# A change to a kernel

A Trainium2 kernel in raw Bass. Each change is traced through the code before it is run; then its result is given, and at the end why.

## The inputs

From the reference program:

~~~python
kernel_name = 'mk_metaformer_d2_conv_nhwc256_r4_c0e1d2'
~~~

The reference program's inputs, by name, type and shape:

~~~text
x: float32 [32, 16, 16, 64]
L0_conv_w1: float32 [3, 3, 64, 64]
L0_conv_b1: float32 [64]
L0_conv_w2: float32 [3, 3, 64, 64]
L0_conv_b2: float32 [64]
L0_ffn_router_w: float32 [8, 64]
L0_ffn_w1: float32 [8, 64, 64]
L0_ffn_b1: float32 [8, 64]
L0_ffn_w2: float32 [8, 64, 64]
L0_ffn_b2: float32 [8, 64]
L1_conv_Wd: float32 [8, 64, 64]
L1_conv_Wc: float32 [64, 512]
L1_conv_bc: float32 [64]
L1_ffn_Wr: float32 [64, 8]
L1_ffn_br: float32 [8]
L1_ffn_W1: float32 [8, 64, 64]
L1_ffn_b1: float32 [8, 64]
L1_ffn_g1: float32 [8, 64]
L1_ffn_be1: float32 [8, 64]
L1_ffn_m1: float32 [8, 64]
L1_ffn_v1: float32 [8, 64]
L1_ffn_W2: float32 [8, 64, 64]
L1_ffn_b2: float32 [8, 64]
L1_ffn_g2: float32 [8, 64]
L1_ffn_be2: float32 [8, 64]
L1_ffn_m2: float32 [8, 64]
L1_ffn_v2: float32 [8, 64]
L1_ffn_Wo: float32 [8, 64, 64]
L1_ffn_bo: float32 [8, 64]
~~~

## The kernel

This version passes the check below. Parts that the changes do not touch are left out, as marked.

~~~python
from contextlib import ExitStack
import concourse.bass as bass
from concourse import mybir
ALU = mybir.AluOpType
ACT = mybir.ActivationFunctionType
AX = mybir.AxisListType
F32 = mybir.dt.float32
F32R = mybir.dt.float32r
P = 128
B, H, W, C = 32, 16, 16, 64
E = 8
T = 4
NP = B // 2
KP = E // 2
# ... lines 15 to 17 left out
NG = 4
GP = NP // NG
# ... lines 20 to 23 left out
EPS_C, EPS_T, EPS_BN = 1e-6, 1e-5, 1e-3
ROUNDS = 3
DIRECTIONS = [(0, -1), (1, -1), (1, 0), (1, 1), (0, 1), (-1, 1), (-1, 0), (-1, -1)]
VECS = ["L0_ffn_b1", "L1_ffn_b1", "L1_ffn_g1", "L1_ffn_be1", "L1_ffn_m1", "L1_ffn_v1",
        "L1_ffn_b2", "L1_ffn_g2", "L1_ffn_be2", "L1_ffn_m2", "L1_ffn_v2"]
ROW = {name: KP * n for n, name in enumerate(VECS)}
ROW_GB1 = KP * len(VECS)
ROW_GB2 = ROW_GB1 + 1
ROW_BC = ROW_GB1 + 2
ROW_ROUTER = ROW_GB1 + 4
NROWS = ROW_ROUTER + E
def wait(eng, sem, value):
    if isinstance(value, int) and value <= 0:
        return
    eng.wait_ge(sem, value)
def rep(ap, axis, n):
    shape = list(ap.shape)
    shape[axis] = n
    return ap.broadcast_to(shape)
def metaformer_kernel(nc, a, out):
    ctx = ExitStack()
    with ctx:
        def sb(name, shape, dt=F32):
            return ctx.enter_context(nc.sbuf_tensor(name, shape, dt))
# ... lines 48 to 51 left out
        bank = [ctx.enter_context(nc.psum_tensor(f"bank{i}", [P, 512], F32)) for i in range(8)]
        x = sb("x", [P, NP, T * C])
        xn = sb("xn", [P, NP, T * C])
# ... lines 55 to 61 stand in the diff
        sel_f = sb("sel_f", [P, KP, P])
        sel = sb("sel", [P, KP, P], F32R)
        rank = sb("rank", [P, E])
        neg_half = sb("neg_half", [P, 16])
        pos_half = sb("pos_half", [P, 16])
# ... lines 67 to 75 stand in the diff
        b2rows = sb("b2rows", [P, C])
        router = sb("router", [P, 2, E], F32R)
        wd = sb("wd", [P, 4, C])
        wc = sb("wc", [C, 8, C])
        wdT = sb("wdT", [C, 8, 2, C])
        wcT = sb("wcT", [C, 8, C])
        vconv = sb("vconv", [P, 8, 2, C], F32R)
        f1f = sb("f1f", [P, E * C])
        f1s = sb("f1s", [P, 2, E * C], F32R)
        f2 = sb("f2", [P, KP, P])
# ... lines 86 to 89 left out
        bn1 = sb("bn1", [P, 2, KP])
        bn2 = sb("bn2", [P, 3, KP])
        bn_t = sb("bn_t", [P, 4, KP])
# ... lines 93 to 101 left out
        sumsq = sb("sumsq", [P, NP])
        xT = sb("xT", [P, 2, GP * P])
# ... lines 104 to 119 stand in the diff
        hl = sb("hl", [P, T2, 2, C], F32R)
# ... lines 121 to 130 left out
        cw = sb("cw", [P, T2, E])
# ... lines 132 to 148 stand in the diff
        S = sem
        x_in = [S(f"x_in{g}") for g in range(NG)]
# ... lines 151 to 164 stand in the diff
            S("m_" + n) for n in ("X", "xs", "L", "route", "C", "cs", "cb", "z", "act", "sc", "l2", "y", "yT", "yo", "res"))
        c_st, c_mv, c_ve, c_rs, c_xc, c_xn, c_hi, c_lo, c_X, c_xp, c_cv, c_cvs, c_bk, c_r1, c_r2 = (
            S("c_" + n) for n in ("st", "mv", "ve", "rs", "xc", "xn", "hi", "lo", "X", "xp", "cv", "cvs", "bk", "r1", "r2"))
# ... lines 168 to 172 left out
        x_dram = a["x"].rearrange("b h w c -> (b h w c)").rearrange("(i p n) -> p i n", p=P, n=T * C)
        o_dram = out.rearrange("b h w c -> (b h w c)").rearrange("(i p n) -> p i n", p=P, n=T * C)
        def blk(t, b):
# ... lines 176 to 191 stand in the diff
            for half in range(2):
                s = slice(C * half, C * (half + 1))
                sp.dma_start(vec_rows[ROW_GB1:ROW_GB1 + 1, s], a["L0_conv_b1"].rearrange("(a c) -> a c", a=1)).then_inc(w_vec, 16)
                sp.dma_start(vec_rows[ROW_GB2:ROW_GB2 + 1, s], a["L0_conv_b2"].rearrange("(a c) -> a c", a=1)).then_inc(w_vec, 16)
                sp.dma_start(vec_rows[ROW_ROUTER:NROWS, s], a["L0_ffn_router_w"]).then_inc(w_vec, 16)
# ... lines 197 to 210 left out
            sp.dma_start(wr[:, :], a["L1_ffn_Wr"]).then_inc(w_ffn, 16)
            sp.dma_start(br[:, :], rep(a["L1_ffn_br"].rearrange("(a e) -> a e", a=1), 0, P)).then_inc(w_ffn, 16)
            for b in range(NB):
                for q in range(2):
                    sp.wait_ge(f_res, 2 * b + q + 1)
# ... lines 216 to 222 stand in the diff
            g.memset(neg_half[:, :], -0.5).then_inc(consts, 1)
            g.memset(pos_half[:, :], 0.5).then_inc(consts, 1)
# ... lines 225 to 238 stand in the diff
            g.memset(same_img[:, :], 0.0).then_inc(consts, 1)
            for e in range(E):
                g.memset(rank[:, e:e + 1], float(E - e)).then_inc(consts, 1)
            pool.wait_ge(consts, 18)
            g.memset(same_img[0:C, 0:C], 1.0).then_inc(consts, 1)
            pool.wait_ge(consts, 19)
            g.memset(same_img[C:P, C:P], 1.0).then_inc(consts, 1)
            pool.wait_ge(consts, 20)
            def fill(tile, value, base, pattern):
# ... lines 248 to 256 stand in the diff
                    n += 1
            for base in (0, -E):
# ... lines 259 to 265 stand in the diff
                g.tensor_scalar(veps[:, :], mv2[:, gr % 2, :, 1], EPS_C, None, ALU.add).then_inc(a_veps, 1)
# ... lines 267 to 270 left out
            for gr in range(NG):
# ... lines 272 to 275 left out
                wait(pool, a_sqj, GP * (gr - 1))
                g.tensor_tensor(xcc[gr % 2][:, :, :], xn[:, GP * gr:GP * (gr + 1), :],
# ... lines 278 to 286 stand in the diff
                g.tensor_scalar(veps[:, 0:T2], mv[:, 0:T2, 1], eps, None, ALU.add).then_inc(s_ve, 1)
# ... lines 288 to 320 left out
            for g_ in range(2, NM + 1):
# ... lines 322 to 324 left out
                if g_ - 1 >= LAG:
                    wait(pool, d_acc, g_ - 1 - LAG)
                    g.tensor_tensor(fsum[:, :, :], fsum[:, :, :], xnc[:, (g_ - 1) % 2, T2:2 * T2], ALU.add).then_inc(d_acc, 1)
            pool.wait_ge(r_dve, R_CTAB)
            for b in range(NB):
                ct = rep(ctab[:, :].rearrange("p (o n) -> p o n", o=1), 1, 2)
                g.tensor_tensor(x[:, 2 * b:2 * b + 2, :], x[:, 2 * b:2 * b + 2, :], ct, ALU.add).then_inc(r_add, 1)
# ... lines 332 to 344 stand in the diff
                last.then_inc(s_st, 1)
                dve.wait_ge(s_st, b + 1)
                for t in range(n):
                    last = v.bn_aggr(mv[:, t, :], stats[:, t, :])
# ... lines 349 to 355 stand in the diff
                wait(dve, a_mv, gr)
# ... lines 357 to 370 left out
            def tok_mult(gr):
# ... lines 372 to 380 left out
                v.tensor_scalar(rmean[:, gr % 2, :], rsum[:, :], 1.0 / M, None, ALU.mult).then_inc(a_rmean, 1)
            def cov(gr):
                dve.wait_ge(a_trace, gr + 1)
                gs = slice(GP * gr, GP * (gr + 1))
                v.reciprocal(rtrace[:, gs], bank[6][:, gs]).then_inc(a_rtr, 1)
# ... lines 386 to 406 stand in the diff
            tok_mult(0)
# ... lines 408 to 412 left out
            tok_stats(3)
# ... lines 414 to 501 stand in the diff
                src = blk(x, b)
                token_stats(b, lambda t: src[:, t, :], T2, m_st, m_mv)
                dve.wait_ge(m_mv, b + 1)
                v.tensor_tensor(xc[:, :, :], src, over(mv[:, 0:T2, 0], T2), ALU.subtract).then_inc(m_xc, 1)
# ... lines 506 to 514 left out
            def route(b, part=None):
# ... lines 516 to 518 left out
                def step(ins):
# ... lines 520 to 613 left out
            def mix_stats(g_):
# ... lines 615 to 621 left out
                for b, s0 in mix_parts(g_):
                    src = blk(x, b)
# ... lines 624 to 704 left out
            for b in range(NB):
                for n in range(8):
# ... lines 707 to 711 left out
                    v.scalar_tensor_tensor(out=scaled[:, n % 2, :], in0=bank[2 + n % 2][:, :], scalar=bn2[:, 2, k:k + 1],
                                           in1=wspread[:, k, :], op0=ALU.max, op1=ALU.mult).then_inc(f_h2, 1)
# ... lines 714 to 716 left out
            ffn_add(NB - 1, 1)
# ... lines 718 to 723 stand in the diff
                    if gr or i:
                        act_e.wait_ge(a_sqj, GP * gr + i)
                    last = s.activation(sqj[:, :], xcc[gr % 2][:, i, :], ACT.Square, accum_out=sumsq[:, GP * gr + i:GP * gr + i + 1])
                    last.then_inc(a_sqj, 1)
                for c in range(2):
# ... lines 729 to 744 stand in the diff
            def evac_x(b, q):
                act_e.wait_ge(m_X, 2 * b + q + 1)
                s.activation(xs[:, b % 2, CH * q:CH * (q + 1)], bank[6 + q][:, :], ACT.Copy).then_inc(m_xs, 1)
            def hi(b, u, s_xn, s_hi, free):
                act_e.wait_ge(s_xn, b + 1)
# ... lines 750 to 804 left out
            def mix_pad(b, q):
# ... lines 806 to 808 left out
                src = bank[6 + q][:, :].rearrange("p (t i r w) -> p i r w t", t=T, i=2, r=H)
# ... lines 810 to 839 left out
            def evac_f(b, q):
                act_e.wait_ge(f_l3, KP * (2 * b + q + 1))
                wait(act_e, f_yo, 2 * b + q - 1)
                s.activation(yTs[:, q, :], bank[4 + q][:, 0:2 * P], ACT.Copy).then_inc(f_yT, 1)
            for b in range(NB):
                for n in range(8):
                    N, k = 8 * b + n, n % KP
# ... lines 847 to 853 stand in the diff
                        evac_f(b - 1, 1)
                    if n == 6:
                        evac_f(b, 0)
            evac_f(NB - 1, 1)
# ... lines 858 to 871 stand in the diff
                for c in range(2):
                    for i in range(GP):
# ... lines 874 to 880 left out
                wait(pe, a_A, gr - 1)
                for i in range(GP):
                    cs_ = slice(P * i, P * (i + 1))
                    for c in range(2):
# ... lines 885 to 968 stand in the diff
                    last = t.transpose(bank[6 + q][:, P * j:P * (j + 1)],
                                       hl[:, T * q + j, :, :].rearrange("p s c -> p (s c)").bitcast(F32), ident[:, :])
# ... lines 971 to 1007 left out
            def back(yt, s_yT, s_yo, b, q):
                pe.wait_ge(s_yT, 2 * b + q + 1)
                o = bank[4 + q][:, 2 * P:4 * P].rearrange("p (h j c) -> p j h c", h=2, j=2)
# ... lines 1011 to 1028 stand in the diff
                moe_c(b, 0)
                moe_c(b, 1)
# ... lines 1031 to 1063 left out
            def mix_conv(b, q):
# ... lines 1065 to 1067 left out
                for d, (dx, dy) in enumerate(DIRECTIONS):
                    src = xp[:, 2 * q:2 * q + 2, 1 - dy:1 - dy + H, 1 - dx:1 - dx + W]
# ... lines 1070 to 1111 left out
            last.then_inc(r_pe, 1)
            pe.wait_ge(r_dve, R_W)
# ... lines 1114 to 1120 stand in the diff
            last.then_inc(r_pe, 1)
            pe.wait_ge(r_dve, R_U8)
# ... lines 1123 to 1125 left out
            for k in range(KP):
                for j in range(T):
                    src = wrep[:, j, 2 * k:2 * k + 2, :].rearrange("p e c -> p (e c)")
# ... lines 1129 to 1140 left out
            def ffn2(N):
                b, n = divmod(N, 8)
                k = n % KP
                pe.wait_ge(f_h1, N + 1)
# ... lines 1145 to 1151 stand in the diff
                q, k = n // KP, n % KP
# ... lines 1153 to 1199 left out
~~~

## The check

Each version is built for the chip and then run in the instruction-level simulator with its race detector on. The run must end, and the outputs must be finite and agree with the reference within bounds. A version can fail by a data race, a semaphore race, a deadlock, NaN or inf, wrong values, a read of memory that it has not written, or a refusal by the build. The simulator fills memory that was never written with NaN and refuses most reads of bytes that still belong to an earlier tile. The race detector takes semaphore waits and drains, with what follows from them, as order. Queue order serves between TensorE's matmuls and transposes, except in the row-tile case below; on another engine it does not order a compute instruction's write after an earlier compute instruction's read, whatever the distance. It also counts as data races, when nothing orders them, two engines on one PSUM bank and 32-partition quadrant, reads included; two matmuls from different row tiles of one tiling mode into one bank and quadrant; and two Pool instructions in which different Q7 cores both read or both write the same 16 partitions, the cores being counted from each operand's start partition. A wait on an engine's compute instruction covers its earlier compute instructions. Most reads of SBUF or PSUM bytes last written under another tensor's name are refused, padding included.

## Change 1, to the kernel above

~~~diff
--- before.py
+++ after.py
@@ -55,7 +55,7 @@
         gate = sb("gate", [P, NP, C])
         xs_ffn = sb("xs_ffn", [P, NB, T2 * P], F32R)
         ident = sb("ident", [P, P])
-        ident15 = sb("ident15", [P, P])
+        two_ident15 = sb("two_ident15", [P, C])
         same_img = sb("same_img", [P, P])
         two_ident = sb("two_ident", [P, C])
         half_mean = sb("half_mean", [P, P])
@@ -67,9 +67,9 @@
         eps_vec = sb("eps_vec", [P, 2 * T2])
         vec_rows = sb("vec_rows", [NROWS, P])
         cols = sb("cols", [P, NROWS])
-        gw1 = sb("gw1", [P, P])
-        gw2 = sb("gw2", [P, P])
-        half_gb2 = sb("half_gb2", [P, 1])
+        gw1 = sb("gw1", [C, C])
+        gw2 = sb("gw2", [C, C])
+        half_gb2 = sb("half_gb2", [C, 1])
         w1f = sb("w1f", [P, E * C])
         w1s = sb("w1s", [P, 2, E * C], F32R)
         w2 = sb("w2", [P, KP, C])
@@ -104,16 +104,17 @@
         rtrace = sb("rtrace", [P, NP])
         trm = sb("trm", [P, NP])
         root = sb("root", [P, NP])
-        Am = sb("Am", [P, NP, P])
-        Ym = sb("Ym", [P, NP, P])
-        Zm = sb("Zm", [P, NP, P])
-        Tm = sb("Tm", [P, NP, P])
-        A15 = Tm
+        Ac = sb("Ac", [P, NP, C])
+        YZ = sb("YZ", [P, NP, 2, C])
+        Zd = sb("Zd", [P, NP, P])
+        Td = sb("Td", [P, NP, P])
         u_sum = sb("u_sum", [P, NP])
-        zu = sb("zu", [P, NP])
-        ycol = sb("ycol", [P, 3, NP])
-        g1 = sb("g1", [P, NP])
-        g2 = sb("g2", [P, 2, NP])
+        u_own = sb("u_own", [P, NP, 2])
+        z_own = sb("z_own", [P, NP, 2])
+        yv = sb("yv", [C, 4, NP, 2])
+        g1 = sb("g1", [C, NP * 2])
+        g2 = sb("g2", [C, NP, 2])
+        gsig = sb("gsig", [P, NP])
         gspread = sb("gspread", [P, NP, C])
         xc = sb("xc", [P, T2, C])
         xnb = sb("xnb", [P, 2, T2, C])
@@ -132,17 +133,17 @@
         chl = sb("chl", [P, T2, P // E, E], F32R)
         xp = sb("xp", [P, 4, PADH, PADW], F32R)
         cvs = sb("cvs", [P, 2, CH])
-        xcn = Zm[:, 0:NP // 2, :].rearrange("p i (u c) -> p (i u) c", c=C)
-        xnc = Ym[:, :, :].rearrange("p (v i) (t c) -> p v (i t) c", v=2, c=C)
+        xcn = Zd[:, 0:NP // 2, :].rearrange("p i (u c) -> p (i u) c", c=C)
+        xnc = YZ[:, :, :, :].rearrange("p (v i) t c -> p v (i t) c", v=2)
         hlc = xn[:, :, :].bitcast(F32R).rearrange("p (v i) (t s c) -> p v (i t) s c", v=2, t=2, s=2)
         fsum = sb("fsum", [P, T2, C])
-        feat = Tm[:, 8:10, :].rearrange("p i (u c) -> p (i u) c", u=2)
-        featT = Tm[0:C, 0:4, :].rearrange("p i n -> p (i n)")
+        feat = Td[:, 8:10, :].rearrange("p i (u c) -> p (i u) c", u=2)
+        featT = Td[0:C, 0:4, :].rearrange("p i n -> p (i n)")
         fl = sb("fl", [P, 4, T, E])
         fm = sb("fm", [P, 4, T])
-        wtT = Tm[0:E, 4:8, :].rearrange("p i n -> p (i n)")
-        wrep = Zm[:, :, :].rearrange("p (t e) (u c) -> p t (e u) c", t=T, u=2)
-        wspread = Am[:, :, :].rearrange("p (k i) n -> p k (i n)", k=KP)
+        wtT = Td[0:E, 4:8, :].rearrange("p i n -> p (i n)")
+        wrep = Zd[:, :, :].rearrange("p (t e) (u c) -> p t (e u) c", t=T, u=2)
+        wspread = YZ[:, :, :, :].rearrange("p (k i) t c -> p k (i t c)", k=KP)
         b2sel = sb("b2sel", [P, KP, E])
         u8 = sb("u8", [E, C])
         ctab = sb("ctab", [P, T * C])
@@ -151,14 +152,14 @@
         w_gate, w_moe, w_conv, w_ffn, w_vec = S("w_gate"), S("w_moe"), S("w_conv"), S("w_ffn"), S("w_vec")
         consts, consts_v, zeroed = S("consts"), S("consts_v"), S("zeroed")
         vecs_ready, cols_ready = S("vecs_ready"), S("cols_ready")
-        w_split = S("w_split")
+        w_hi, w_lo, f2_scaled, b2_sel, diag_zero = (S(n) for n in ("w_hi", "w_lo", "f2_scaled", "b2_sel", "diag_zero"))
         bn_step, bn_pow, s2_spread = S("bn_step"), S("bn_pow"), S("s2_spread")
         conv_wT, conv_wTs, conv_v, conv_vs = S("conv_wT"), S("conv_wTs"), S("conv_v"), S("conv_vs")
         a_stats, a_mv, a_veps, a_rstd, a_xc, a_xn = (S(n) for n in ("a_stats", "a_mv", "a_veps", "a_rstd", "a_xc", "a_xn"))
         a_rsum, a_rmean, a_xcc, a_sq, a_xT, a_xTs, a_gram = (S(n) for n in ("a_rsum", "a_rmean", "a_xcc", "a_sq", "a_xT", "a_xTs", "a_gram"))
-        a_trace, a_rtr, a_trm, a_root, a_A, a_A15, a_Z0, a_P0, a_Y0 = (S(n) for n in ("a_trace", "a_rtr", "a_trm", "a_root", "a_A", "a_A15", "a_Z0", "a_P0", "a_Y0"))
-        n_P, n_T, n_YZ, n_Y, n_Z = (S(n) for n in ("n_P", "n_T", "n_YZ", "n_Y", "n_Z"))
-        a_u, a_zu, a_zus, a_w, a_y = (S(n) for n in ("a_u", "a_zu", "a_zus", "a_w", "a_y"))
+        a_trace, a_rtr, a_trm, a_root, a_A, a_Z0, a_Zd, a_P0, a_Y0 = (S(n) for n in ("a_trace", "a_rtr", "a_trm", "a_root", "a_A", "a_Z0", "a_Zd", "a_P0", "a_Y0"))
+        n_P, n_T, n_YZ, n_C, n_Z = (S(n) for n in ("n_P", "n_T", "n_YZ", "n_C", "n_Z"))
+        a_us, a_u, a_zu, a_zus, a_w, a_yi, a_y = (S(n) for n in ("a_us", "a_u", "a_zu", "a_zus", "a_w", "a_yi", "a_y"))
         g_c1, g_r1, g_c2, g_s, g_sp, g_G, g_done = (S(n) for n in ("g_c1", "g_r1", "g_c2", "g_s", "g_sp", "g_G", "g_done"))
         m_gx, m_x1, m_st, m_mv, m_ve, m_rs, m_xc, m_xn, m_hi, m_lo, m_xr = (S("m_" + n) for n in ("gx", "x1", "st", "mv", "ve", "rs", "xc", "xn", "hi", "lo", "xr"))
         m_X, m_xs, m_L, m_route, m_C, m_cs, m_cb, m_z, m_act, m_sc, m_l2, m_y, m_yT, m_yo, m_res = (
@@ -176,16 +177,18 @@
             return t[:, bass.ds(2 * b, 2), :].rearrange("p i (t c) -> p (i t) c", c=C)
         def slots(g):
             return slice(0 if g < NB else T2, T2 if g < LAG else 2 * T2)
+        def halves(j):
+            return slice(C * j, C * (j + 1))
+        def on_diag(t, gr, j):
+            return t[halves(j), GP * gr:GP * (gr + 1), halves(j)]
         block = ctx.enter_context(nc.Block())
         @block.sync
         def _(sp):
             for g in range(NG):
                 sp.dma_start(x[:, GP * g:GP * (g + 1), :], x_dram[:, GP * g:GP * (g + 1), :]).then_inc(x_in[g], 16)
-            sp.wait_ge(zeroed, 7)
-            for half in range(2):
-                s = slice(C * half, C * (half + 1))
-                sp.dma_start(gw1[s, s], a["L0_conv_w1"][1, 1]).then_inc(w_gate, 16)
-                sp.dma_start(gw2[s, s], a["L0_conv_w2"][1, 1]).then_inc(w_gate, 16)
+            sp.dma_start(gw1[:, :], a["L0_conv_w1"][1, 1]).then_inc(w_gate, 16)
+            sp.dma_start(gw2[:, :], a["L0_conv_w2"][1, 1]).then_inc(w_gate, 16)
+            sp.wait_ge(zeroed, 3)
             for name in VECS:
                 sp.dma_start(vec_rows[ROW[name]:ROW[name] + KP, :],
                              a[name].rearrange("(k two) h -> k (two h)", two=2)).then_inc(w_vec, 16)
@@ -216,7 +219,7 @@
                     sp.dma_start(o_dram[:, 2 * b + q:2 * b + q + 1, :], x[:, 2 * b + q:2 * b + q + 1, :]).then_inc(stored, 16)
             sp.wait_ge(stored, 16 * NP)
         R_FEAT, R_FEATT, R_LOG, R_MAX, R_SUB, R_SUM, R_REC, R_W, R_WREP, R_WT, R_U8, R_CTAB, R_WS = range(1, 14)
-        W_GATE, W_VEC, W_MOE, W_CONV, W_FFN = 64, 16 * (len(VECS) + 7), 96, 48, 16 * 9
+        W_GATE, W_VEC, W_MOE, W_CONV, W_FFN = 32, 16 * (len(VECS) + 7), 96, 48, 16 * 9
         @block.gpsimd
         def _(pool):
             g = nc.gpsimd
@@ -225,14 +228,10 @@
             g.memset(eps_vec[:, 0:T2], EPS_C).then_inc(consts, 1)
             g.memset(eps_vec[:, T2:2 * T2], EPS_T).then_inc(consts, 1)
             g.memset(vec_rows[:, :], 0.0).then_inc(zeroed, 1)
-            g.memset(gw1[:, :], 0.0).then_inc(zeroed, 1)
-            g.memset(gw2[:, :], 0.0).then_inc(zeroed, 1)
             g.memset(b2rows[:, :], 0.0).then_inc(zeroed, 1)
             g.memset(f2[:, :, :], 0.0).then_inc(zeroed, 1)
-            g.memset(fsum[:, :, :], 0.0).then_inc(zeroed, 1)
-            g.memset(b2sel[:, :, :], 0.0).then_inc(zeroed, 1)
             g.memset(ident[:, :], 0.0).then_inc(consts, 1)
-            g.memset(ident15[:, :], 0.0).then_inc(consts, 1)
+            g.memset(two_ident15[:, :], 0.0).then_inc(consts, 1)
             g.memset(two_ident[:, :], 0.0).then_inc(consts, 1)
             g.memset(half_mean[:, :], 0.0).then_inc(consts, 1)
             g.memset(sel_f[:, :, :], 0.0).then_inc(consts, 1)
@@ -248,9 +247,8 @@
                 return g.affine_select(out=tile, in_=tile, compare_op=ALU.not_equal, fill=value, base=base,
                                        pattern=pattern, channel_multiplier=1)
             fill(ident[:, :], 1.0, 0, [[-1, P]]).then_inc(consts, 1)
-            fill(ident15[:, :], 1.5, 0, [[-1, P]]).then_inc(consts, 1)
-            n = 22
-            for tile, value, step in ((two_ident, 1.0, (0, -C)), (half_mean, 1.0 / B, (0, -C, C))):
+            n = 21
+            for tile, value, step in ((two_ident, 1.0, (0, -C)), (two_ident15, 1.5, (0, -C)), (half_mean, 1.0 / B, (0, -C, C))):
                 for base in step:
                     pool.wait_ge(consts, n)
                     fill(tile[:, :], value, base, [[-1, tile.shape[1]]]).then_inc(consts, 1)
@@ -259,7 +257,7 @@
                 pool.wait_ge(consts, n)
                 fill(sel_f[:, :, :].rearrange("p k (u h) -> p k u h", u=2), 1.0, base, [[-2, KP], [-1, 2], [0, C]]).then_inc(consts, 1)
                 n += 1
-            pool.wait_ge(zeroed, 7)
+            pool.wait_ge(zeroed, 3)
             def tok_rstd(gr):
                 pool.wait_ge(a_mv, gr + 1)
                 wait(pool, a_rstd, gr)
@@ -278,9 +276,33 @@
                                 rep(rmean[:, gr % 2, :].rearrange("p (n o) -> p n o", o=1), 2, M), ALU.subtract).then_inc(a_xcc, 1)
             pool.wait_ge(a_trm, 1)
             g.tensor_tensor(root[:, :], trm[:, :], pos_half[:, :], ALU.pow).then_inc(a_root, 1)
+            g.memset(xp[:, :, :, :].bitcast(F32), 0.0).then_inc(consts_v, 1)
+            g.memset(chl[:, :, :, :].bitcast(F32), 0.0).then_inc(consts_v, 1)
+            g.memset(fsum[:, :, :], 0.0).then_inc(consts_v, 1)
+            pool.wait_ge(consts_v, 3)
+            pool.wait_ge(cols_ready, 1)
+            col = lambda name: cols[:, ROW[name]:ROW[name] + KP]
+            for i, n in enumerate("12"):
+                g.tensor_scalar(bn_t[:, 2 * i, :], col("L1_ffn_v" + n), EPS_BN, None, ALU.add).then_inc(bn_step, 1)
             for i in range(2):
                 pool.wait_ge(bn_step, i + 1)
                 g.tensor_tensor(bn_t[:, 2 * i + 1, :], bn_t[:, 2 * i, :], neg_half[:, 0:KP], ALU.pow).then_inc(bn_pow, 1)
+            for i, (n, bn) in enumerate((("1", bn1), ("2", bn2))):
+                pool.wait_ge(bn_pow, i + 1)
+                k = 2 + 4 * i
+                g.tensor_tensor(bn[:, 0, :], bn_t[:, 2 * i + 1, :], col("L1_ffn_g" + n), ALU.mult).then_inc(bn_step, 1)
+                g.tensor_tensor(bn_t[:, 2 * i, :], col("L1_ffn_b" + n), col("L1_ffn_m" + n), ALU.subtract).then_inc(bn_step, 1)
+                pool.wait_ge(bn_step, k + 2)
+                g.tensor_tensor(bn_t[:, 2 * i + 1, :], bn_t[:, 2 * i, :], bn[:, 0, :], ALU.mult).then_inc(bn_step, 1)
+                pool.wait_ge(bn_step, k + 3)
+                g.tensor_tensor(bn[:, 1, :], bn_t[:, 2 * i + 1, :], col("L1_ffn_be" + n), ALU.add).then_inc(bn_step, 1)
+            pool.wait_ge(bn_step, 10)
+            g.tensor_scalar(bn2[:, 2, :], bn2[:, 1, :], -1.0, None, ALU.mult).then_inc(bn_step, 1)
+            for i, (lo, src, high) in enumerate(((router[:, 1, :], cols[:, ROW_ROUTER:NROWS], router[:, 0, :]),
+                                                 (w1s[:, 1, :], w1f[:, :], w1s[:, 0, :]),
+                                                 (f1s[:, 1, :], f1f[:, :], f1s[:, 0, :]))):
+                pool.wait_ge(w_hi, i + 1)
+                g.tensor_tensor(lo, src, high.bitcast(F32), ALU.subtract).then_inc(w_lo, 1)
             pool.wait_ge(g_done, 2)
             def norm_rstd(b, eps, s_mv, s_ve, s_rs, s_used):
                 pool.wait_ge(s_mv, b + 1)
@@ -332,13 +354,6 @@
         @block.vector
         def _(dve):
             v = nc.vector
-            def split(hi, lo, src):
-                v.tensor_copy(hi, src).then_inc(w_split, 1)
-                split.n += 1
-                dve.wait_ge(w_split, split.n)
-                v.tensor_tensor(lo, src, hi.bitcast(F32), ALU.subtract).then_inc(w_split, 1)
-                split.n += 1
-            split.n = 0
             def token_stats(b, src, n, s_st, s_mv, free=None):
                 for t in range(n):
                     last = v.bn_stats(stats[:, t, :], src(t))
@@ -349,7 +364,10 @@
                 last.then_inc(s_mv, 1)
             def over(col, n, c=C):
                 return rep(col.rearrange("p (n o) -> p n o", o=1), 2, c)
-            flat = lambda t, gr: t[:, GP * gr:GP * (gr + 1), :].rearrange("p i n -> p (i n)")
+            v.memset(Zd[:, :, :], 0.0).then_inc(diag_zero, 1)
+            v.memset(Td[:, :, :], 0.0).then_inc(diag_zero, 1)
+            v.memset(z_own[:, :, :], 0.0).then_inc(diag_zero, 1)
+            v.memset(b2sel[:, :, :], 0.0).then_inc(diag_zero, 1)
             def tok_stats(gr):
                 dve.wait_ge(x_in[gr], 16)
                 xg = x[:, GP * gr:GP * (gr + 1), :].rearrange("p i (t c) -> p (i t) c", c=C)
@@ -386,21 +404,13 @@
                 v.tensor_scalar(trm[:, gs], bank[6][:, gs], 1.0 / M, None, ALU.mult).then_inc(a_trm if gr == NG - 1 else a_rtr, 1)
                 dve.wait_ge(a_rtr, 2 * gr + 1)
                 dve.wait_ge(a_gram, gr + 1)
-                for i in range(GP):
-                    last = v.scalar_tensor_tensor(out=Am[:, GP * gr + i, :], in0=bank[gr % 2][:, P * i:P * (i + 1)],
-                                                  scalar=rtrace[:, GP * gr + i:GP * gr + i + 1], in1=same_img[:, :],
-                                                  op0=ALU.mult, op1=ALU.mult)
+                for j in range(2):
+                    gram = bank[gr % 2][halves(j), :].rearrange("p (i n) -> p i n", n=P)[:, :, halves(j)]
+                    last = v.tensor_tensor(Ac[halves(j), gs, :], gram, over(rtrace[halves(j), gs], GP), ALU.mult)
                 last.then_inc(a_A, 1)
                 dve.wait_ge(a_A, gr + 1)
-                i15 = rep(ident15[:, :].rearrange("p (o n) -> p o n", o=1), 1, GP)
-                v.tensor_scalar(A15[:, gs, :], Am[:, gs, :], 1.5, None, ALU.mult).then_inc(a_A15, 1)
-                v.scalar_tensor_tensor(out=Zm[:, gs, :], in0=Am[:, gs, :], scalar=-0.5, in1=i15,
+                v.scalar_tensor_tensor(out=YZ[:, gs, 1, :], in0=Ac[:, gs, :], scalar=-0.5, in1=rep(two_ident15[:, :].rearrange("p (o n) -> p o n", o=1), 1, GP),
                                        op0=ALU.mult, op1=ALU.add).then_inc(a_Z0, 1)
-            def first_y(gr):
-                dve.wait_ge(a_P0, gr + 1)
-                dve.wait_ge(a_A15, gr + 1)
-                v.scalar_tensor_tensor(out=flat(Ym, gr), in0=bank[2 + gr % 2][:, :], scalar=-0.5, in1=flat(A15, gr),
-                                       op0=ALU.mult, op1=ALU.add).then_inc(a_Y0, 1)
             tok_stats(0)
             tok_sub(0)
             tok_stats(1)
@@ -414,88 +424,77 @@
             tok_mult(2)
             tok_sub(3)
             cov(1)
-            first_y(0)
+            dve.wait_ge(vecs_ready, 1)
+            v.tensor_copy(cols[:, :], bank[7][:, 0:NROWS]).then_inc(cols_ready, 1)
             tok_mult(3)
+            dve.wait_ge(cols_ready, 1)
+            v.tensor_scalar(half_gb2[:, :], cols[0:C, ROW_GB2:ROW_GB2 + 1], 0.5, None, ALU.mult).then_inc(cols_ready, 1)
             cov(2)
-            first_y(1)
             cov(3)
-            first_y(2)
-            first_y(3)
-            for r in range(ROUNDS):
-                for gr in range(NG):
-                    n = NG * r + gr
-                    dve.wait_ge(n_P, n + 1)
-                    i15 = rep(ident15[:, :].rearrange("p (o n) -> p o n", o=1), 1, GP)
-                    v.scalar_tensor_tensor(out=Tm[:, GP * gr:GP * (gr + 1), :],
-                                           in0=bank[gr % 2][:, :].rearrange("p (i n) -> p i n", n=P), scalar=-0.5, in1=i15,
-                                           op0=ALU.mult, op1=ALU.add).then_inc(n_T, 1)
-                    if gr >= 1:
-                        dve.wait_ge(n_YZ, n)
-                        v.tensor_copy(flat(Zm, gr - 1), bank[4 + (gr - 1) % 2][:, :]).then_inc(n_Z, 1)
-                dve.wait_ge(n_YZ, NG * (r + 1))
-                v.tensor_copy(flat(Zm, NG - 1), bank[4 + (NG - 1) % 2][:, :]).then_inc(n_Z, 1)
-            dve.wait_ge(vecs_ready, 1)
-            v.tensor_copy(cols[:, :], bank[0][:, 0:NROWS]).then_inc(cols_ready, 1)
-            dve.wait_ge(cols_ready, 1)
-            v.tensor_scalar(half_gb2[:, :], cols[:, ROW_GB2:ROW_GB2 + 1], 0.5, None, ALU.mult).then_inc(cols_ready, 1)
-            dve.wait_ge(n_Y, NG * ROUNDS)
-            v.tensor_reduce(u_sum[:, :], Ym[:, :, :], AX.X, ALU.add).then_inc(a_u, 1)
+            def diagonals(n):
+                gr = n % NG
+                dve.wait_ge(n_YZ, n + 1)
+                for j in range(2):
+                    z = bank[2 + gr % 2][halves(j), :].rearrange("p (i s c) -> p i s c", s=2, c=C)[:, :, 1, :]
+                    last = v.tensor_copy(on_diag(Zd, gr, j), z)
+                last.then_inc(n_Z, 1)
+            def row_sums(gr):
+                gs = slice(GP * gr, GP * (gr + 1))
+                dve.wait_ge(n_C, NG * (ROUNDS - 1) + gr + 1)
+                v.tensor_reduce(u_sum[:, gs], YZ[:, gs, 0, :], AX.X, ALU.add).then_inc(a_us, 1)
+                dve.wait_ge(a_us, gr + 1)
+                own = rep(same_img[:, 0:P:C].rearrange("p (o n) -> p o n", o=1), 1, GP)
+                v.tensor_tensor(u_own[:, gs, :], over(u_sum[:, gs], GP, 2), own, ALU.mult).then_inc(a_u, 1)
+            dve.wait_ge(diag_zero, 4)
+            for n in range(NG * ROUNDS):
+                gr = n % NG
+                dve.wait_ge(n_P, n + 1)
+                for j in range(2):
+                    p = bank[gr % 2][halves(j), 0:GP * C].rearrange("p (i c) -> p i c", c=C)
+                    i15 = rep(two_ident15[halves(j), :].rearrange("p (o n) -> p o n", o=1), 1, GP)
+                    last = v.scalar_tensor_tensor(out=on_diag(Td, gr, j), in0=p, scalar=-0.5, in1=i15, op0=ALU.mult, op1=ALU.add)
+                last.then_inc(n_T, 1)
+                if 1 <= n <= NG * (ROUNDS - 1):
+                    diagonals(n - 1)
+                if n > NG * (ROUNDS - 1):
+                    row_sums(gr - 1)
+                if n == 7:
+                    dve.wait_ge(bn_step, 11)
+                    for half in range(2):
+                        first = b2sel[halves(half), :, :].rearrange("p k e -> p (k e)")
+                        v.tensor_copy(first[:, half:half + 3 * (E + 2) + 1:E + 2], bn2[halves(half), 1, :]).then_inc(b2_sel, 1)
+                if n == 8:
+                    dve.wait_ge(s2_spread, 1)
+                    dve.wait_ge(w_ffn, W_FFN)
+                    v.tensor_tensor(f2[:, :, :], f2[:, :, :], bank[6][:, :].rearrange("p (k n) -> p k n", n=P), ALU.mult).then_inc(f2_scaled, 1)
+                if n == 10:
+                    dve.wait_ge(conv_vs, 1)
+                    v8 = bank[7][:, :].rearrange("p (d o) -> p d o", d=8)
+                    v.tensor_tensor(vconv[:, :, 1, :], v8, vconv[:, :, 0, :].bitcast(F32), ALU.subtract).then_inc(conv_vs, 1)
+            row_sums(NG - 1)
+            for j in range(2):
+                v.tensor_scalar(yv[:, 1, :, j], u_sum[halves(j), :], 1.5 / C, None, ALU.mult).then_inc(a_yi, 1)
+            dve.wait_ge(a_root, 1)
+            for j in range(2):
+                v.tensor_copy(yv[:, 0, :, j], root[halves(j), :]).then_inc(a_yi, 1)
             dve.wait_ge(a_zu, 1)
-            v.tensor_copy(zu[:, :], bank[7][:, 0:NP]).then_inc(a_zus, 1)
-            dve.wait_ge(a_u, 1)
-            v.tensor_scalar(ycol[:, 0, :], u_sum[:, :], 1.5 / C, None, ALU.mult).then_inc(a_y, 1)
+            for j in range(2):
+                v.tensor_copy(z_own[halves(j), :, j], bank[4][0:C, j:2 * NP:2]).then_inc(a_zus, 1)
             dve.wait_ge(a_w, 1)
+            dve.wait_ge(a_yi, 4)
+            yf = yv[:, :, :, :].rearrange("p k i j -> p k (i j)")
+            v.scalar_tensor_tensor(out=yf[:, 2, :], in0=bank[5][0:C, 0:2 * NP], scalar=-0.5 / C, in1=yf[:, 1, :],
+                                   op0=ALU.mult, op1=ALU.add).then_inc(a_y, 1)
             dve.wait_ge(a_y, 1)
-            v.scalar_tensor_tensor(out=ycol[:, 1, :], in0=bank[6][:, 32:32 + NP], scalar=-0.5 / C, in1=ycol[:, 0, :],
-                                   op0=ALU.mult, op1=ALU.add).then_inc(a_y, 1)
-            dve.wait_ge(a_y, 2)
-            dve.wait_ge(a_root, 1)
-            v.tensor_tensor(ycol[:, 2, :], ycol[:, 1, :], root[:, :], ALU.mult).then_inc(a_y, 1)
+            v.tensor_tensor(yf[:, 3, :], yf[:, 2, :], yf[:, 0, :], ALU.mult).then_inc(a_y, 1)
             dve.wait_ge(g_s, 1)
-            v.tensor_scalar(g2[:, 1, :], g2[:, 0, :], 0.5, 0.5, ALU.mult, ALU.add).then_inc(g_sp, 1)
-            dve.wait_ge(g_sp, 1)
-            v.tensor_tensor(gspread[:, :, :], over(g2[:, 1, :], NP), rep(two_ident[:, :].rearrange("p (o c) -> p o c", o=1), 1, NP),
-                            ALU.mult).then_inc(g_sp, 1)
-            split(router[:, 0, :], router[:, 1, :], cols[:, ROW_ROUTER:NROWS])
-            dve.wait_ge(w_moe, W_MOE)
-            split(w1s[:, 0, :], w1s[:, 1, :], w1f[:, :])
-            dve.wait_ge(w_ffn, W_FFN)
-            split(f1s[:, 0, :], f1s[:, 1, :], f1f[:, :])
-            v.tensor_copy(sel[:, :, :], sel_f[:, :, :]).then_inc(w_split, 1)
-            assert split.n == 6
-            col = lambda name: cols[:, ROW[name]:ROW[name] + KP]
-            for i, n in enumerate("12"):
-                v.tensor_scalar(bn_t[:, 2 * i, :], col("L1_ffn_v" + n), EPS_BN, None, ALU.add).then_inc(bn_step, 1)
-            for i, (n, bn) in enumerate((("1", bn1), ("2", bn2))):
-                dve.wait_ge(bn_pow, i + 1)
-                k = 2 + 4 * i
-                v.tensor_tensor(bn[:, 0, :], bn_t[:, 2 * i + 1, :], col("L1_ffn_g" + n), ALU.mult).then_inc(bn_step, 1)
-                v.tensor_tensor(bn_t[:, 2 * i, :], col("L1_ffn_b" + n), col("L1_ffn_m" + n), ALU.subtract).then_inc(bn_step, 1)
-                dve.wait_ge(bn_step, k + 2)
-                v.tensor_tensor(bn_t[:, 2 * i + 1, :], bn_t[:, 2 * i, :], bn[:, 0, :], ALU.mult).then_inc(bn_step, 1)
-                dve.wait_ge(bn_step, k + 3)
-                v.tensor_tensor(bn[:, 1, :], bn_t[:, 2 * i + 1, :], col("L1_ffn_be" + n), ALU.add).then_inc(bn_step, 1)
-            dve.wait_ge(bn_step, 10)
-            v.tensor_scalar(bn2[:, 2, :], bn2[:, 1, :], -1.0, None, ALU.mult).then_inc(bn_step, 1)
-            for k in range(KP):
-                for half in range(2):
-                    s = slice(C * half, C * (half + 1))
-                    v.tensor_copy(b2sel[s, k, 2 * k + half:2 * k + half + 1], bn2[s, 1, k:k + 1]).then_inc(bn_step, 1)
-            dve.wait_ge(s2_spread, 1)
-            v.tensor_tensor(f2[:, :, :], f2[:, :, :], bank[5][:, :].rearrange("p (k n) -> p k n", n=P), ALU.mult).then_inc(bn_step, 1)
-            dve.wait_ge(conv_wT, 1)
-            for half in range(2):
-                last = v.tensor_copy(wdT[:, :, half, :], bank[2][0:C, :].rearrange("p (d c) -> p d c", d=8))
-            last.then_inc(conv_wTs, 1)
-            v.tensor_copy(wcT[:, :, :].rearrange("p d c -> p (d c)"), bank[3][0:C, :]).then_inc(conv_wTs, 1)
-            dve.wait_ge(conv_v, 1)
-            v8 = bank[4][:, :].rearrange("p (d o) -> p d o", d=8)
-            v.tensor_copy(vconv[:, :, 0, :], v8).then_inc(conv_vs, 1)
-            dve.wait_ge(conv_vs, 1)
-            v.tensor_tensor(vconv[:, :, 1, :], v8, vconv[:, :, 0, :].bitcast(F32), ALU.subtract).then_inc(conv_vs, 1)
-            v.memset(xp[:, :, :, :].bitcast(F32), 0.0).then_inc(consts_v, 1)
-            v.memset(chl[:, :, :, :].bitcast(F32), 0.0).then_inc(consts_v, 1)
-            dve.wait_ge(consts_v, 2)
+            for j in range(2):
+                v.tensor_scalar(gsig[halves(j), :], g2[:, :, j], 0.5, 0.5, ALU.mult, ALU.add).then_inc(g_sp, 1)
+            dve.wait_ge(g_sp, 2)
+            for i in range(2):
+                h8 = slice(8 * i, 8 * (i + 1))
+                v.tensor_tensor(gspread[:, h8, :], over(gsig[:, h8], 8), rep(two_ident[:, :].rearrange("p (o c) -> p o c", o=1), 1, 8),
+                                ALU.mult).then_inc(g_sp, 1)
             def moe_norm(b):
                 dve.wait_ge(m_x1, b + 1)
                 wait(dve, m_ve, b)
@@ -718,6 +717,16 @@
         @block.scalar
         def _(act_e):
             s = nc.scalar
+            def z_diagonals(gr):
+                act_e.wait_ge(a_Z0, gr + 1)
+                act_e.wait_ge(diag_zero, 1)
+                for j in range(2):
+                    last = s.activation(on_diag(Zd, gr, j), YZ[halves(j), GP * gr:GP * (gr + 1), 1, :], ACT.Copy)
+                last.then_inc(a_Zd, 1)
+            def first_y(gr):
+                act_e.wait_ge(a_P0, gr + 1)
+                s.activation(YZ[:, GP * gr:GP * (gr + 1), 0, :], bank[2 + gr % 2][:, 0:GP * C].rearrange("p (i c) -> p i c", c=C),
+                             ACT.Copy).then_inc(a_Y0, 1)
             for gr in range(NG):
                 act_e.wait_ge(a_xcc, gr + 1)
                 for i in range(GP):
@@ -729,16 +738,41 @@
                     act_e.wait_ge(a_xT, 2 * gr + c + 1)
                     wait(act_e, a_gram, gr)
                     s.activation(xT[:, c, :], bank[4 + c][:, :], ACT.Copy).then_inc(a_xTs, 1)
-            for r in range(ROUNDS):
-                for gr in range(NG):
-                    act_e.wait_ge(n_YZ, NG * r + gr + 1)
-                    s.activation(Ym[:, GP * gr:GP * (gr + 1), :].rearrange("p i n -> p (i n)"), bank[2 + gr % 2][:, :],
-                                 ACT.Copy).then_inc(n_Y, 1)
+                if gr:
+                    z_diagonals(gr - 1)
+                    first_y(gr - 1)
+            z_diagonals(NG - 1)
+            first_y(NG - 1)
+            for n in range(NG * ROUNDS):
+                gr = n % NG
+                act_e.wait_ge(n_YZ, n + 1)
+                s.activation(YZ[:, GP * gr:GP * (gr + 1), :, :].rearrange("p i s c -> p (i s c)"), bank[2 + gr % 2][:, :],
+                             ACT.Copy).then_inc(n_C, 1)
+                if n == 0:
+                    act_e.wait_ge(cols_ready, 1)
+                    act_e.wait_ge(w_moe, W_MOE)
+                    act_e.wait_ge(w_ffn, W_FFN)
+                    s.activation(router[:, 0, :], cols[:, ROW_ROUTER:NROWS], ACT.Copy).then_inc(w_hi, 1)
+                if n == 1:
+                    s.activation(w1s[:, 0, :], w1f[:, :], ACT.Copy).then_inc(w_hi, 1)
+                if n == 2:
+                    s.activation(f1s[:, 0, :], f1f[:, :], ACT.Copy).then_inc(w_hi, 1)
+                if n == 3:
+                    act_e.wait_ge(consts, 30)
+                    s.activation(sel[:, :, :], sel_f[:, :, :], ACT.Copy).then_inc(w_hi, 1)
+                if n in (4, 5):
+                    act_e.wait_ge(conv_wT, 1)
+                    s.activation(wdT[:, :, n - 4, :], bank[4][0:C, :].rearrange("p (d c) -> p d c", d=8), ACT.Copy).then_inc(conv_wTs, 1)
+                if n == 6:
+                    s.activation(wcT[:, :, :].rearrange("p d c -> p (d c)"), bank[5][0:C, :], ACT.Copy).then_inc(conv_wTs, 1)
+                if n == 9:
+                    act_e.wait_ge(conv_v, 1)
+                    s.activation(vconv[:, :, 0, :], bank[7][:, :].rearrange("p (d o) -> p d o", d=8), ACT.Copy).then_inc(conv_vs, 1)
             act_e.wait_ge(g_c1, 1)
             act_e.wait_ge(cols_ready, 2)
-            s.activation(g1[:, :], bank[7][:, 32:32 + NP], ACT.Relu, bias=cols[:, ROW_GB1:ROW_GB1 + 1]).then_inc(g_r1, 1)
+            s.activation(g1[:, :], bank[6][0:C, 0:2 * NP], ACT.Relu, bias=cols[0:C, ROW_GB1:ROW_GB1 + 1]).then_inc(g_r1, 1)
             act_e.wait_ge(g_c2, 1)
-            s.activation(g2[:, 0, :], bank[6][:, 64:64 + NP], ACT.Tanh, scale=0.5, bias=half_gb2[:, 0:1]).then_inc(g_s, 1)
+            s.activation(g2[:, :, :].rearrange("p i j -> p (i j)"), bank[7][0:C, 0:2 * NP], ACT.Tanh, scale=0.5, bias=half_gb2[:, 0:1]).then_inc(g_s, 1)
             for i in range(2):
                 act_e.wait_ge(g_G, i + 1)
                 s.activation(gate[:, 8 * i:8 * (i + 1), :].rearrange("p i c -> p (i c)"), bank[i][:, :], ACT.Copy).then_inc(g_done, 1)
@@ -847,7 +881,7 @@
                     act_e.wait_ge(f_z1, N + 1)
                     wait(act_e, f_z2, N - 1)
                     if N == 0:
-                        act_e.wait_ge(bn_step, 19)
+                        act_e.wait_ge(bn_step, 11)
                     s.activation(act[:, n % 2, :], bank[6 + n % 2][:, :], ACT.Relu, scale=bn1[:, 0, k:k + 1],
                                  bias=bn1[:, 1, k:k + 1]).then_inc(f_h1, 1)
                     if n == 2 and b:
@@ -858,14 +892,14 @@
         @block.tensor
         def _(pe):
             t = nc.tensor
-            def square_a(gr):
-                pe.wait_ge(a_A, gr + 1)
+            def first_product(gr):
+                pe.wait_ge(a_Zd, gr + 1)
                 wait(pe, a_Y0, gr - 1)
                 for i in range(GP):
                     k = GP * gr + i
-                    last = t.matmul(bank[2 + gr % 2][:, P * i:P * (i + 1)], Am[:, k, :], Am[:, k, :], start=True, stop=True)
+                    last = t.matmul(bank[2 + gr % 2][:, C * i:C * (i + 1)], Zd[:, k, :], Ac[:, k, :], start=True, stop=True)
                 last.then_inc(a_P0, 1)
-            pe.wait_ge(consts, 29)
+            pe.wait_ge(consts, 30)
             for gr in range(NG):
                 pe.wait_ge(a_xcc, gr + 1)
                 wait(pe, a_xTs, 2 * gr)
@@ -885,84 +919,83 @@
                         last = t.matmul(bank[gr % 2][:, cs_], xT[:, c, cs_], xT[:, c, cs_], start=(c == 0), stop=(c == 1))
                 last.then_inc(a_gram, 1)
                 if gr:
-                    square_a(gr - 1)
-            square_a(NG - 1)
-            def prod_p(r, gr):
-                n = NG * r + gr
-                pe.wait_ge(a_Y0, gr + 1)
-                if r == 0:
-                    pe.wait_ge(a_Z0, gr + 1)
+                    first_product(gr - 1)
+                if gr == 1:
+                    pe.wait_ge(w_vec, W_VEC)
+                    t.transpose(bank[7][:, 0:NROWS], vec_rows[:, :], ident[0:NROWS, 0:NROWS]).then_inc(vecs_ready, 1)
+            first_product(NG - 1)
+            def prod_p(n):
+                gr = n % NG
+                if n < NG:
+                    pe.wait_ge(a_Y0, gr + 1)
                     pe.wait_ge(a_A, NG)
-                wait(pe, n_Y, n - NG + 1)
+                wait(pe, n_C, n - NG + 1)
                 wait(pe, n_Z, n - NG + 1)
                 wait(pe, n_T, n - 1)
                 for i in range(GP):
                     k = GP * gr + i
-                    last = t.matmul(bank[gr % 2][:, P * i:P * (i + 1)], Zm[:, k, :], Ym[:, k, :], start=True, stop=True)
+                    last = t.matmul(bank[gr % 2][:, C * i:C * (i + 1)], Zd[:, k, :], YZ[:, k, 0, :], start=True, stop=True)
                 last.then_inc(n_P, 1)
-            def prod_yz(r, gr):
-                n = NG * r + gr
+            def prod_yz(n):
+                gr = n % NG
                 pe.wait_ge(n_T, n + 1)
-                wait(pe, n_Y, n - 1)
-                wait(pe, n_Z, n - 1)
-                if r == 0:
+                wait(pe, n_C, n - 1)
+                wait(pe, n_Z, min(n - 1, NG * (ROUNDS - 1)))
+                if n == 0:
                     pe.wait_ge(a_Y0, NG)
-                for b0, src in ((2, Ym), (4, Zm)):
-                    for i in range(GP):
-                        k = GP * gr + i
-                        last = t.matmul(bank[b0 + gr % 2][:, P * i:P * (i + 1)], Tm[:, k, :], src[:, k, :], start=True, stop=True)
+                for i in range(GP):
+                    k = GP * gr + i
+                    last = t.matmul(bank[2 + gr % 2][:, P * i:P * (i + 1)], Td[:, k, :],
+                                    YZ[:, k, :, :].rearrange("p s c -> p (s c)"), start=True, stop=True)
                 last.then_inc(n_YZ, 1)
-            for r in range(ROUNDS):
-                prod_p(r, 0)
-                prod_p(r, 1)
-                prod_yz(r, 0)
-                prod_p(r, 2)
-                prod_yz(r, 1)
-                prod_p(r, 3)
-                prod_yz(r, 2)
-                prod_yz(r, 3)
-            pe.wait_ge(w_vec, W_VEC)
-            pe.wait_ge(n_T, NG * ROUNDS)
-            t.transpose(bank[0][:, 0:NROWS], vec_rows[:, :], ident[0:NROWS, 0:NROWS]).then_inc(vecs_ready, 1)
-            pe.wait_ge(a_u, 1)
-            pe.wait_ge(n_Z, NG * ROUNDS)
+            prod_p(0)
+            prod_p(1)
+            for n in range(NG * ROUNDS):
+                prod_yz(n)
+                if n + 2 < NG * ROUNDS:
+                    prod_p(n + 2)
+                if n == 2:
+                    pe.wait_ge(w_conv, W_CONV)
+                    pe.wait_ge(a_xTs, 2 * NG)
+                    for k in range(4):
+                        t.transpose(bank[4][0:C, P * k:P * (k + 1)], wd[:, k, :], ident[:, :])
+                    for d in range(8):
+                        last = t.transpose(bank[5][0:C, C * d:C * (d + 1)], wc[:, d, :], ident[0:C, 0:C])
+                    last.then_inc(conv_wT, 1)
+                if n == 6:
+                    pe.wait_ge(bn_step, 10)
+                    pe.wait_ge(a_trm, 1)
+                    for k in range(KP):
+                        last = t.transpose(bank[6][:, P * k:P * (k + 1)], rep(bn2[:, 0, k:k + 1], 1, P), ident[:, :])
+                    last.then_inc(s2_spread, 1)
+                if n == 7:
+                    pe.wait_ge(conv_wTs, 3)
+                    pe.wait_ge(cols_ready, 1)
+                    for d in range(8):
+                        last = t.matmul(bank[7][:, C * d:C * (d + 1)],
+                                        wdT[:, d, :, :].rearrange("p o c -> p (o c)"),
+                                        wcT[:, d, :], start=True, stop=True)
+                    last.then_inc(conv_v, 1)
             for i in range(NP):
-                last = t.matmul(bank[7][:, i:i + 1], Zm[:, i, :], u_sum[:, i:i + 1], start=True, stop=True)
+                if i % GP == 0:
+                    pe.wait_ge(a_u, i // GP + 1)
+                last = t.matmul(bank[4][0:C, 2 * i:2 * i + 2], YZ[:, i, 1, :], u_own[:, i, :], start=True, stop=True)
             last.then_inc(a_zu, 1)
-            pe.wait_ge(a_zus, 1)
-            pe.wait_ge(a_trm, 1)
-            pe.wait_ge(a_rtr, 7)
+            pe.wait_ge(a_zus, 2)
             for i in range(NP):
-                last = t.matmul(bank[6][:, 32 + i:33 + i], Ym[:, i, :], zu[:, i:i + 1], start=True, stop=True)
+                last = t.matmul(bank[5][0:C, 2 * i:2 * i + 2], YZ[:, i, 0, :], z_own[:, i, :], start=True, stop=True)
             last.then_inc(a_w, 1)
-            pe.wait_ge(a_y, 3)
+            pe.wait_ge(a_y, 2)
             pe.wait_ge(w_gate, W_GATE)
-            t.matmul(bank[7][:, 32:32 + NP], gw1[:, :], ycol[:, 2, :], start=True, stop=True).then_inc(g_c1, 1)
+            pe.wait_ge(f2_scaled, 1)
+            t.matmul(bank[6][0:C, 0:2 * NP], gw1[:, :], yv[:, 3, :, :].rearrange("p i j -> p (i j)"), start=True, stop=True).then_inc(g_c1, 1)
             pe.wait_ge(g_r1, 1)
-            t.matmul(bank[6][:, 64:64 + NP], gw2[:, :], g1[:, :], start=True, stop=True).then_inc(g_c2, 1)
-            pe.wait_ge(g_sp, 2)
-            pe.wait_ge(cols_ready, 1)
+            pe.wait_ge(conv_vs, 2)
+            t.matmul(bank[7][0:C, 0:2 * NP], gw2[:, :], g1[:, :], start=True, stop=True).then_inc(g_c2, 1)
             for i in range(2):
+                pe.wait_ge(g_sp, 3 + i)
                 t.matmul(bank[i][:, :], same_img[:, :], gspread[:, 8 * i:8 * (i + 1), :].rearrange("p i c -> p (i c)"),
                          start=True, stop=True).then_inc(g_G, 1)
-            pe.wait_ge(bn_step, 10)
-            pe.wait_ge(n_Z, NG * ROUNDS)
-            for k in range(KP):
-                last = t.transpose(bank[5][:, P * k:P * (k + 1)], rep(bn2[:, 0, k:k + 1], 1, P), ident[:, :])
-            last.then_inc(s2_spread, 1)
-            pe.wait_ge(w_conv, W_CONV)
-            pe.wait_ge(n_Y, NG * ROUNDS)
-            for k in range(4):
-                t.transpose(bank[2][0:C, P * k:P * (k + 1)], wd[:, k, :], ident[:, :])
-            for d in range(8):
-                last = t.transpose(bank[3][0:C, C * d:C * (d + 1)], wc[:, d, :], ident[0:C, 0:C])
-            last.then_inc(conv_wT, 1)
-            pe.wait_ge(conv_wTs, 2)
-            for d in range(8):
-                last = t.matmul(bank[4][:, C * d:C * (d + 1)],
-                                wdT[:, d, :, :].rearrange("p o c -> p (o c)"),
-                                wcT[:, d, :], start=True, stop=True)
-            last.then_inc(conv_v, 1)
             def moe_x(b, q):
                 pe.wait_ge(m_lo, b + 1)
                 for j in range(T):
@@ -1011,18 +1044,13 @@
                 for j in range(2):
                     last = t.transpose(o[:, j], yt[:, q, P * j:P * (j + 1)], ident[:, :])
                 last.then_inc(s_yo, 1)
-            pe.wait_ge(g_c2, 1)
-            pe.wait_ge(g_s, 1)
-            pe.wait_ge(a_zus, 1)
             moe_x(0, 0)
             moe_x(0, 1)
-            pe.wait_ge(w_split, 7)
+            pe.wait_ge(w_lo, 3)
             moe_logits(0, 0)
             moe_logits(0, 1)
             pe.wait_ge(g_done, 2)
-            pe.wait_ge(conv_wTs, 2)
-            pe.wait_ge(conv_vs, 2)
-            pe.wait_ge(bn_step, 20)
+            pe.wait_ge(w_hi, 4)
             for b in range(NB):
                 more = b + 1 < NB
                 pe.wait_ge(m_chl, 2 * b + 2)
@@ -1114,7 +1142,7 @@
             for j in range(T):
                 last = t.transpose(bank[3][0:E, P * j:P * (j + 1)], fl[:, 3, j, :], ident[:, :])
             last.then_inc(r_pe, 1)
-            pe.wait_ge(bn_step, 19)
+            pe.wait_ge(b2_sel, 2)
             pe.wait_ge(c_r2, 2 * NB)
             for k in range(KP):
                 last = t.matmul(bank[4][0:E, 0:C], b2sel[:, k, :], fo[:, k, :], start=(k == 0), stop=(k == KP - 1))
@@ -1145,7 +1173,7 @@
                 wait(pe, f_h2, N - 1)
                 if N < 2:
                     pe.wait_ge(r_dve, R_WS + 3)
-                    pe.wait_ge(bn_step, 20)
+                    pe.wait_ge(f2_scaled, 1)
                 t.matmul(bank[2 + n % 2][:, :], f2[:, k, :], act[:, n % 2, :], start=True, stop=True).then_inc(f_z2, 1)
             def ffn3(N):
                 b, n = divmod(N, 8)
~~~

### Trace

1. Hunks in order.
- Buffers: `two_ident15` [P,C]; `gw1`, `gw2`, `half_gb2` compacted to C partitions; `Am/Ym/Zm/Tm` become `Ac`, `YZ`, `Zd`, `Td`; new `u_own`, `z_own`, `yv`, `gsig`; aliases `xnc`, `wspread` move to `YZ`, `xcn`, `wrep` to `Zd`, `feat`, `featT`, `wtT` to `Td`.
- Semaphores: `w_split` splits into `w_hi`, `w_lo`; `n_Y` gives way to `n_C`; `f2_scaled`, `b2_sel`, `diag_zero`, `a_Zd`, `a_us`, `a_yi` are new.
- SP: gate loads without `zeroed`, `W_GATE` 32, `zeroed` 3.
- Pool: fewer memsets, fills ending at 30; takes `xp`, `chl`, `fsum` memsets, batch-norm folding and the low parts.
- DVE: zeroes `Zd`, `Td`, `z_own`, `b2sel`; compact covariance; `diagonals`, `row_sums`, new tail.
- ACT: `z_diagonals`, `first_y`, copies of Y and Z together, weight copies between rounds.
- PE: `first_product`, `prod_p(n)`, `prod_yz(n)` with both products in bank 2 or 3, conv and bn work in banks 4 to 7 between rounds.

2. Does the constant count still fit? Memsets give 4 (`neg_half`, `pos_half`, two `eps_vec`), then `ident`, `two_ident15`, `two_ident`, `half_mean`, `sel_f`, `same_img` = 10, eight `rank` = 18, two `same_img` blocks = 20. The `ident` fill makes 21 = `n`. Fills then number 2 + 2 + 3 = 7, giving 28, and two `sel_f` give 30. PE's `wait_ge(consts, 30)` and ACT's match. `zeroed` gets `vec_rows`, `b2rows`, `f2` = 3, as waited. `w_gate` gets two DMAs = 32.

3. Who writes `gw1`, `gw2` completely? Each [64,64] DMA fills the whole tensor, so no memset is needed.

4. Are off-diagonal blocks of `Zd`, `Td`, `z_own` written before PE reads K=128? DVE memsets come first on its queue. ACT waits `diag_zero` 1 before `z_diagonals`, and PE waits `a_Zd`. `Td` diagonals follow `dve.wait_ge(diag_zero, 4)`, and PE waits `n_T`. `z_own` is covered by the same wait. These close.

5. Algebra and shapes. `first_product` computes Zd.T @ Ac, [128,64] per pair, hence 1.5A − 0.5A², with Z0 from `two_ident15`. `prod_yz` multiplies `Td` by a 128-column `YZ[:, k]`, four pairs filling 512 columns, one bank. `u_own` multiplies by `same_img[:, 0:P:C]`, columns 0 and 64, thus (1,0) on the low half and (0,1) on the high half. Bank 4 column 2i+j is Z_j u_j on 64 partitions. The strided `b2sel` write takes flat indices 10k+half, the last 30 and 31 of 32. All are in bounds.

6. Batch-norm counts: two adds give 2; each loop pass adds 4, reaching 6 and 10; the negation gives 11. PE waits 10, DVE and ACT wait 11. `w_hi` reaches 4 and `w_lo` 3. `conv_wTs` gets 3 from n=4, 5, 6, which PE awaits after n=7's `prod_yz`; ACT's copy at n=6 needs only `n_YZ` 7, already issued. DVE at n=8 wants `s2_spread`, issued after n=6. No cycle appears among these.

7. Aliases: does `wspread` in `YZ` now trample `xnc`? `wspread` follows the router chain, which follows the finished `fsum`. The printed chain through feature, logits and `R_WREP` supports this, though the precise waits are in left-out lines. It is not the deciding place.

8. Can bank reuse by PE overtake readers? For `prod_yz(n)`, the bank is 2+n%2, last filled by n−2. `wait(pe, n_C, n - 1)` covers ACT's copy of n−2. `wait(pe, n_Z, min(n - 1, 8))` covers `diagonals(n-2)`: at n=2 it needs 1, at n=9 it needs 8, and beyond that no diagonals read exists, since they run for indices 0 to 7. PE against each reader is ordered. `prod_p(n)` in bank n%2 waits `n_T` n−1, so DVE's read of n−2 is over.

9. Are the two readers ordered against each other? Before, Y sat in bank 2 or 3 for ACT and Z in bank 4 or 5 for DVE. Now one bank holds both. ACT at n=0 does `act_e.wait_ge(n_YZ, 1)` and reads `bank[2][:, :]`, all 128 partitions, then increments `n_C`. DVE in trip n=1 calls `diagonals(0)`, which does `dve.wait_ge(n_YZ, 1)` and reads `bank[2][halves(j), :]` with `[:, :, 1, :]`, first partitions 0–63, then 64–127. Same bank, all four quadrants, two engines.

10. Could another wait give the order indirectly? Before `diagonals(0)`, DVE waits `n_P` 2 and increments `n_T`. `prod_p(1)` has `wait(pe, n_C, -2)`, which is no wait. Nothing there carries `n_C` 1. In the other direction, ACT's copy waits only `n_YZ`; before it come `z_diagonals(3)` and `first_y(3)`, which precede `prod_yz(0)` and know nothing of `n_Z`. So neither direction is ordered.

11. A middle trip: `diagonals(5)` at n=6 waits `n_P` 7 and `n_YZ` 6. `prod_p(6)` awaited `n_C` 3, i.e. copies 0 to 2 only. ACT's copy 5 on bank 3 waits `n_YZ` 6. Unordered again. The last, `diagonals(7)` at n=8, has `n_P` 9, carrying `n_C` 5 and via `prod_yz(7)` `n_C` 6; copy 7 needs `n_C` 8. Open as well, so all eight pairs are exposed.

12. Does being reads on different columns excuse it? The Trainium skill's PSUM page states that ScalarE-read with VectorE-read on one bank and quadrant raises the collision error, disjoint columns included. The check counts it likewise.

13. Remaining places, briefly. `first_y` reads bank 2 or 3 on ACT alone, after `a_P0`; covariance reads bank 0 or 1 on DVE alone. `vconv` high on ACT then low on DVE in bank 7 is ordered by `conv_vs`. The partition-shifting copies start at 0 or 64, and each has one PSUM input at most.

14. Weighing: counts, shapes and build legality hold where printed. The ACT copy and DVE `diagonals` of the same bank have no order in either direction from the first Newton step onward, on every schedule. The forecast is a PSUM bank conflict reported as a data race.

Verdict before the run: it fails with a data race (chance of passing: 4 in 100).

### Result

The version failed with a data race.

~~~text
PsumBankConflict: PSUM bank conflict (core 0): Activation READ(bank2) and the earlier DVE READ(bank2) both use PSUM bank 2, partitions 0-31, and nothing orders them: the earlier instruction is DVE instruction #175 and engine Activation is only synchronized with DVE instructions through #172.
Prior Instruction I-710 : DVE TensorCopy wait:S[n_YZ]>=1 out=[dt.float32@Zd_set:[[2048, 64], [128, 4], [1, 64]]] in=[dt.float32@bank2_set+64:[[512, 64], [128, 4], [1, 64]]] 
Current Instruction I-2471 : ACT Activation wait:S[n_YZ]>=1 out=[dt.float32@YZ_set:[[2048, 128], [1, 512]]] in=[dt.float32@bank2_set:[[512, 128], [1, 512]], 0, 1, 0] func=ActivationFunctionType.Copy  update:S[n_C]++1
~~~

## Trying a fix

Steps 9 to 11 found it: I-710 is `diagonals(0)`, I-2471 ACT's first Y and Z copy; both wait only `n_YZ` 1 and read bank 2. The repair tried here is to order each pair; making `diagonals` wait for `n_C` n+1 closes all eight.

~~~diff
--- before.py
+++ after.py
@@ -434,5 +434,5 @@
             def diagonals(n):
                 gr = n % NG
-                dve.wait_ge(n_YZ, n + 1)
+                dve.wait_ge(n_C, n + 1)
                 for j in range(2):
                     z = bank[2 + gr % 2][halves(j), :].rearrange("p (i s c) -> p i s c", s=2, c=C)[:, :, 1, :]
~~~

Copy n waits for `n_YZ` n+1, so `n_C` n+1 carries the product too. The next writer, `prod_yz(n+2)`, already waits for both readers. No cycle appears: trip n has raised `n_T` before `diagonals(n-1)`, and copy n-1 needs only products and side work issued earlier. The remaining risk is a fault that this early stop hid, likely in the moved `consts_v` order or the shared `YZ` aliases. Chance of passing: 85 in 100.

The patched version passed the check.

The run confirms that no second fault was hidden behind the first for this check; the patched version was not run on a chip. The patch cures the fault: each of the eight `diagonals` calls now reads after the ACT copy of the same product. It gives up the overlap of those two reads, which the rule forbids, and also the order in which DVE reads first, which the rule allows. All eight calls share the patched line, so no further place shows the slip.

## Why change 1 failed

The deciding rule is in the Trainium skill's PSUM page: two engines on one bank and quadrant at once collide, reads and disjoint columns included. By that page a chip raises `PSUM_COLLISION` and readers mostly get wrong data when the reads overlap. Overlap is possible here, since one count releases both (not run). Before the change, ACT evacuated Y from bank 2 or 3 and DVE evacuated Z from bank 4 or 5, so the two readers shared no bank.

The trace in hindsight. Steps 9 to 12 decided it. Steps 9 to 11 hold: one count releases both readers, and no other wait orders them. Step 12 states the rule rightly, but its premise of different columns is false here: ACT's copy reads all 512 columns of the bank, the Z columns that `diagonals` reads among them. In step 11, `n_YZ` 6 also brings `n_C` 4 through `prod_yz(5)`, still short of the 6 needed. The failing run shows the first pair; the other seven follow from the code. Step 7 rested on left-out router waits. The patched version, which keeps those aliases, settles that doubt for the check.

To carry over. When a change puts into one PSUM bank two matmul outputs that different engines evacuate, and both engines read the same 32-partition quadrant, check the evacuating reads against each other as well as each against TensorE, since waiting on the same producer count gives them no mutual order.
